# A change to a kernel

A Trainium2 kernel in raw Bass. Each change is traced through the code before it is run; then its result is given, and at the end why.

## The inputs

From the reference program:

~~~python
kernel_name = 'mk_cond_seq_d2_seqx_r8_5b48ae'
~~~

The reference program's inputs, by name, type and shape:

~~~text
x: float32 [32, 128, 128]
cond_1024: float32 [32, 128]
mask_BxSxSx11_ik0: int32 [32, 128, 128, 11]
L0_cond_W_mod: float32 [128, 768]
L0_cond_b_mod: float32 [768]
L0_cond_W_qkv: float32 [128, 3072]
L0_cond_W_out: float32 [1024, 128]
L0_cond_b_out: float32 [128]
L0_cond_W1: float32 [128, 512]
L0_cond_b1: float32 [512]
L0_cond_W2: float32 [512, 128]
L0_cond_b2: float32 [128]
L1_cond_W_self: float32 [128, 256]
L1_cond_b_self: float32 [128]
L1_cond_w_bias: float32 [11]
L1_cond_b_bias: float32 []
L1_cond_Wq: float32 [2, 128, 128]
L1_cond_bq: float32 [2, 128]
L1_cond_Wk: float32 [2, 128, 128]
L1_cond_bk: float32 [2, 128]
L1_cond_Wout: float32 [2, 16, 8, 128]
L1_cond_bout: float32 [2, 128]
~~~

## The kernel

This version passes the check below. Parts that the changes do not touch are left out, as marked.

~~~python
import numpy as np
import concourse.bass as bass
from concourse import mybir
from contextlib import ExitStack
B, T, D = 32, 128, 128
PAIRS = B // 2
HEADS, DH = 16, 64
INNER = HEADS * DH
CHUNKS = INNER // 128
MLP = 512
MCH = MLP // 128
EPS = 1e-5
# ... lines 13 to 18 left out
COLS = 8
BM = 2 * NG
# ... lines 21 to 27 left out
class Kept:
    pass
# ... lines 30 to 32 left out
        self.parts = parts
class Step:
    def __init__(self, half, par):
        self.half, self.par, self.n = half, par, half * 2 + par
# ... lines 37 to 40 left out
def setup_phase(nc, g, a, ctx):
    def sb(name, shape, dt=F32):
        return ctx.enter_context(nc.sbuf_tensor(name, shape, dt))
    def sem(name):
        return ctx.enter_context(nc.semaphore(name))
# ... lines 46 to 78 left out
    FIRST = 2
# ... lines 80 to 106 left out
        for dst, src in kept:
            sp.dma_start(dst, src).then_inc(g.kept_loaded, 16)
    def gpsimd(pool):
        pool.memset(g.ident[:], 0.0).then_inc(ident_steps, 1)
        pool.wait_ge(ident_steps, 1)
        pool.affine_select(out=g.ident[:], in_=g.ident[:], compare_op=ALU.not_equal, fill=1.0, base=0,
                           pattern=[[-1, 128]], channel_multiplier=1).then_inc(ident_steps, 1)
        small = [(b2T[:], a["b2T"]), (b_outT[:], a["b_out"].rearrange("(p o) -> p o", o=1))]
        for dst, src in small:
            pool.dma_start(dst, src).then_inc(small_loaded, 16)
# ... lines 117 to 121 left out
    def scalar(act):
        act.wait_ge(cond_loaded, 16)
        act.activation(sigT[:], cT[:], ACT.Exp, scale=-1.0).then_inc(sig_exp, 1)
        for k in range(4):
            cast(act, k)
    def cast(act, k):
# ... lines 128 to 162 left out
    def split(dve, k):
        n = ORDER[k]
        cols = slice(n * SPLIT, (n + 1) * SPLIT)
        dve.wait_ge(hi_ready, k + 1)
        dve.scalar_tensor_tensor(out=g.wq_lo[:, cols], in0=w_raw[:, cols],
                                 scalar=QSCALE if n < 2 else 1.0,
                                 in1=g.wq_hi[:, cols].bitcast(F32),
                                 op0=ALU.mult, op1=ALU.subtract).then_inc(g.part_split[k], 1)
# ... lines 171 to 176 left out
    def tensor(pe):
        pe.wait_ge(ident_steps, 2)
        multiply_identity(pe, WARM)
        pe.wait_ge(silu_steps, 3)
        make_columns(pe, 0)
# ... lines 182 to 200 left out
def edge_phase(nc, g, ctx):
    def sem(name):
        return ctx.enter_context(nc.semaphore(name))
    TS = T // PAIRS
# ... lines 205 to 220 left out
        at = bass.ds(i * TS, TS) if not isinstance(i, int) else slice(i * TS, i * TS + TS)
        return g.sums[:, which].rearrange("p (j t) -> p j t", j=CELLS // TS)[:, :, at]
    def load(sp, i):
        toks = bass.ds(i * TS, TS) if not isinstance(i, int) else slice(i * TS, i * TS + TS)
        sp.dma_start(raw[:, 0:BM, :].rearrange("p r l -> p (r l)"),
                     adj_p[i][:, :, 0:NG, :].rearrange("b t m l -> t b (m l)")).then_inc(cells_loaded, 16)
        for c in range(ROWCH):
            dst = raw[:, BM + c * TS:BM + c * TS + TS, :].rearrange("p t l -> p (t l)")
            rows = g.adj[8 * c:8 * c + 8, 0:MAIN, toks, :] if c < 4 else g.adj[:, MAIN:NG, toks, :]
            sp.dma_start(dst, rows.rearrange("b m t l -> b m (t l)")).then_inc(cells_loaded, 16)
    def cast(act, i):
# ... lines 232 to 234 left out
    def sum_cells(dve, i):
# ... lines 236 to 241 left out
    def sum_labels(dve, i):
# ... lines 243 to 252 left out
    def make_bias(dve):
        first = slice(0, PAIRS * BM)
# ... lines 255 to 261 left out
    def make_turned_bias(dve):
        first = slice(0, PAIRS * BM)
# ... lines 264 to 268 left out
        for src, at in from_rows(g.bank[0]):
# ... lines 270 to 273 left out
        for src, at in from_rows(g.bank[1]):
# ... lines 275 to 278 left out
    return Programs(load=load, wait_raw_free=wait_raw_free, cast=cast, sum_cells=sum_cells, weigh=weigh, sum_labels=sum_labels,
                    turn_sums=turn_sums, make_bias=make_bias,
                    make_turned_bias=make_turned_bias)
def attention_phase(nc, g, ctx, setup, ffn, graph, edges):
    def sb(name, shape, dt=F32):
        return ctx.enter_context(nc.sbuf_tensor(name, shape, dt))
    def sem(name):
        return ctx.enter_context(nc.semaphore(name))
    x_in = sb("x_in", [128, 2, D])
    x_res = sb("x_res", [128, 2, D])
    gate_cols = sb("gate_cols", [128, 2, 2])
# ... lines 290 to 294 left out
    xhat = sb("xhat", [128, 2, D])
    shsc = sb("shift_scale", [128, 2, 2])
    xT_hi = [sb(f"xT_hi{n}", [128, 2 * T], F32R) for n in range(2)]
    xT_lo = [sb(f"xT_lo{n}", [128, 2 * T], F32R) for n in range(2)]
# ... lines 299 to 307 left out
    oT_hi = sb("oT_hi", [128, CHUNKS, 2, T], F32R)
# ... lines 309 to 326 stand in the diff
            return PROLOGUE
        if n == PAIRS:
# ... lines 329 to 341 stand in the diff
        names = [use[0] for use in uses(s.n)]
        return before + sum(1 for use in uses(s.n)[:names.index(name) + 1] if counted(use))
    x_loaded = sem("x_loaded")
    residual_loaded = sem("residual_loaded")
    x1_stored = g.x1_stored
# ... lines 347 to 350 left out
    xhat_ready = sem("xhat_ready")
# ... lines 352 to 354 left out
    gate_cols_ready = sem("gate_cols_ready")
    turned_back = sem("turned_back")
    shsc_ready = sem("shsc_ready")
# ... lines 358 to 365 stand in the diff
    rsum_ready = sem("rsum_ready")
    p_ready = sem("p_ready")
# ... lines 368 to 374 stand in the diff
    def unit_of(s, half, b):
        return s.n * 4 + (2 * half + b)
# ... lines 377 to 383 left out
        at = bass.ds(s.n * 2, 2) if not isinstance(s.n, int) else slice(2 * s.n, 2 * s.n + 2)
        return g.modT[:, at, which]
    LAST = Step((PAIRS - 1) // 2, (PAIRS - 1) % 2)
    FIRST, BEFORE, DONE = Step(0, 0), Step(-1, 1), Step(PAIRS // 2, 0)
    def run_bodies(eng, body, last_body):
        body(Step(0, 0))
        body(Step(0, 1))
# ... lines 391 to 398 stand in the diff
        eng.dma_start(x_res[:], g.x_p[s.n]).then_inc(residual_loaded, 16)
    def sync(sp):
        def body(s):
# ... lines 402 to 407 stand in the diff
                load_residual(sp, s)
            if more(s, 1):
                edges.parts["wait_raw_free"](sp, s.n + 1)
                edges.parts["load"](sp, s.n + 1)
        load_x(sp, FIRST)
        setup.parts["load_condition"](sp)
        def load_next(sp):
            sp.wait_ge(xhat_ready, 2)
            load_x(sp, Step(0, 1))
        setup.sync(sp, load_next)
        load_residual(sp, FIRST)
        for k in range(6):
            sp.wait_ge(g.part_split[k], 1)
# ... lines 421 to 428 stand in the diff
            pool.wait_ge(ln_stats_made, s.n * 4 + 4)
            pool.tensor_tensor(rstd[:], meanvar[:, :, 1], ln_const[:, 0], ALU.add).then_inc(ln_var_eps, 1)
            pool.wait_ge(ln_var_eps, s.n + 1)
            pool.tensor_tensor(rstd[:], rstd[:], ln_const[:, 1], ALU.pow).then_inc(ln_rstd_made, 1)
        def normalise(s, half, b):
            pool.wait_ge(rsum_ready, unit_of(s, half, b) + 1)
            p = p_of(half, b)
            for grp in range(2):
                heads = slice(4 * grp, 4 * grp + 4)
                pool.tensor_tensor(p[:, heads, :], p[:, heads, :],
                                   p_rsum[:, b, heads].unsqueeze(2).broadcast_to([128, 4, T]),
                                   ALU.mult).then_inc(p_ready, 1)
        def body(s):
            normalise(s, 0, 1)
            if at(s, 1):
                pool.wait_ge(g.kept_loaded, KEPT * 16)
            if more(s, -1):
# ... lines 446 to 451 stand in the diff
        setup.gpsimd(pool)
# ... lines 453 to 455 left out
        rstd_of(FIRST)
        graph.parts["mask_values"](pool)
        normalise(FIRST, 0, 0)
# ... lines 459 to 470 stand in the diff
        def turn_x(s, name, pair):
            pe.wait_ge(xhat_ready, pair.n * 2 + 2)
            wait_empty(pe, s, name)
            dst = work_ps[bank_of(s, name)]
            for b in range(2):
                last = pe.transpose(dst[:, b * T:b * T + T], xhat[:, b, :], g.ident[:])
            last.then_inc(bank_full[bank_of(s, name)], 1)
        def project_qk(s, name, parts=(None, None)):
            c, par = (QK0 + QK1).index(name), (s.par + 1) % 2
            if name == QK0[0]:
                pe.wait_ge(xT_split, s.n * 2 + 4)
            wait_empty(pe, s, name)
            bank = bank_of(s, name)
            for which in range(2):
                dst = work_ps[bank][:, which * 256:which * 256 + 256]
# ... lines 486 to 493 left out
            last.then_inc(bank_full[bank], 1)
        def project_v(s, name):
# ... lines 496 to 501 left out
            dst = work_ps[bank]
# ... lines 503 to 518 left out
        def turn_p(s, half, b):
# ... lines 520 to 545 left out
        def project_out(s, half):
# ... lines 547 to 559 left out
            dst = work_ps[bank][:, 0:2 * T]
# ... lines 561 to 567 left out
        def turn_back(s):
            pe.wait_ge(gated, s.n)
            dst = work_ps[bank_of(s, "out")]
            for b in range(2):
                last = pe.transpose(dst[:, (2 + b) * T:(3 + b) * T], gatedT[:, b, :], g.ident[:])
            last.then_inc(turned_back, 1)
        def body(s):
# ... lines 575 to 596 left out
            if more(s, -1):
                turn_back(s)
            turn_p(s, 1, 0)
            project_qk(s, "qk1a")
            project_v(s, "v1b")
            turn_p(s, 1, 1)
            project_qk(s, "qk1b")
# ... lines 604 to 636 stand in the diff
        setup.parts["stay_awake"](pe)
        pe.wait_ge(xT_split, 2)
# ... lines 639 to 662 left out
    def scalar(act):
# ... lines 664 to 668 left out
        def save_turned(s, half, b):
            name = turn_name(half, b, 1)
            wait_full(act, s, name)
            bank = bank_of(s, name)
            act.activation(pT[b][:, 4:8, :].rearrange("p m t -> p (m t)"), work_ps[bank],
                           ACT.Copy).then_inc(bank_free[bank], 1)
        def exps(s, half, b, first, count):
# ... lines 676 to 683 left out
        def body(s):
# ... lines 685 to 711 left out
            exps(nxt, 0, 0, 3, 2)
            save_turned(s, 1, 1)
            save(s, "qk1b")
            save(s, "qk1c")
            exps(nxt, 0, 0, 5, 2)
            save(s, "qk1d")
# ... lines 718 to 743 stand in the diff
        save(BEFORE, "qk0d")
        setup.parts["cast"](act, 5)
        save(BEFORE, "qk1a")
        save(BEFORE, "qk1b")
        exps(FIRST, 0, 0, 0, 8)
# ... lines 749 to 752 left out
    def vector(dve):
# ... lines 754 to 762 left out
        def ln_apply(s):
            dve.wait_ge(ln_rstd_made, s.n + 1)
            for b in range(2):
                dve.tensor_scalar(xhat[:, b, :], x_in[:, b, :], meanvar[:, b, 0:1], rstd[:, b:b + 1],
                                  ALU.subtract, ALU.mult).then_inc(xhat_ready, 1)
        def modulate(s, name, pair):
# ... lines 769 to 786 left out
        def invert_sums(s, half, b):
            dve.wait_ge(exp_done, unit_of(s, half, b) * 8 + 8)
            dve.reciprocal(p_rsum[:, b, :], p_sum[:, b, :]).then_inc(rsum_ready, 1)
        def save_turned(s, half, b):
            name = turn_name(half, b, 0)
            wait_full(dve, s, name)
            bank = bank_of(s, name)
            dve.tensor_copy(pT[b][:, 0:4, :].rearrange("p m t -> p (m t)"),
                            work_ps[bank]).then_inc(bank_free[bank], 1)
# ... lines 796 to 799 left out
        def save_oT_high(s, half, b):
            at_step, name, bank, src = oT_at(s, half, b)
            wait_full(dve, at_step, name)
            dve.tensor_copy(oT_hi[:, 4 * half:4 * half + 4, b, :], src).then_inc(oT_high, 1)
        def save_oT_low(s, half, b):
            at_step, name, bank, src = oT_at(s, half, b)
            dve.wait_ge(oT_high, unit_of(s, half, b) + 1)
            dve.tensor_tensor(oT_lo[:, 4 * half:4 * half + 4, b, :], src,
                              oT_hi[:, 4 * half:4 * half + 4, b, :].bitcast(F32),
                              ALU.subtract).then_inc(bank_free[bank], 1)
        def split_w_out():
            dve.wait_ge(w_out_high, 1)
            dve.tensor_tensor(g.w_out_lo[:], g.w_out_raw, g.w_out_hi[:].bitcast(F32),
                              ALU.subtract).then_inc(w_out_split, 1)
        def gate(s):
            dve.tensor_copy(gate_cols[:], pair_cols(step_from(s, -1), slice(6, 8))).then_inc(gate_cols_ready, 1)
            dve.wait_ge(gate_cols_ready, s.n)
            wait_full(dve, s, "out")
            src = work_ps[bank_of(s, "out")]
# ... lines 819 to 822 left out
        def residual(s):
            dve.wait_ge(residual_loaded, s.n * 16)
            if not at(s, 1):
                dve.wait_ge(x1_stored, (s.n - 1) * 16)
# ... lines 827 to 829 left out
            dve.tensor_tensor(flat(x1), work_ps[bank][:, 2 * T:4 * T], flat(x_res),
                              ALU.add).then_inc(bank_free[bank], 1)
        def save_v(s, name):
            wait_full(dve, s, name)
            bank = bank_of(s, name)
# ... lines 835 to 840 stand in the diff
                save_oT_high(prev, 1, 1)
            invert_sums(s, 0, 1)
# ... lines 843 to 845 left out
            save_turned(s, 0, 0)
            row_max(s, 1, 1)
            save_turned(s, 0, 1)
# ... lines 849 to 854 stand in the diff
                ln_aggregate()
# ... lines 856 to 861 stand in the diff
            save_oT_low(s, 0, 0)
            save_oT_high(s, 0, 1)
            invert_sums(s, 1, 1)
            row_max(nxt, 0, 0)
            if more(s, -1):
                residual(s)
            save_oT_low(s, 0, 1)
            save_turned(s, 1, 0)
            row_max(nxt, 0, 1)
            save_turned(s, 1, 1)
            edges.parts["sum_cells"](dve, s.n)
            if at(s, 1):
# ... lines 874 to 879 stand in the diff
                split_w_out()
            if at(s, 1):
# ... lines 882 to 887 stand in the diff
            invert_sums(LAST, 0, 1)
            row_max(LAST, 1, 0)
# ... lines 890 to 915 stand in the diff
            bank = bank_of(BEFORE, name)
            dve.tensor_copy(qk_dst(name), work_ps[bank]).then_inc(bank_free[bank], 1)
# ... lines 918 to 920 left out
        part["make_silu"](dve)
        ln_apply(FIRST)
        part["save_columns"](dve, slice(0, 2))
        part["wait_first_columns"](dve)
# ... lines 925 to 946 left out
    def store_last_x1(sp):
        wait_free(sp, DONE, "out")
        sp.dma_start(g.x1_p[PAIRS - 1], x1[:]).then_inc(x1_stored, 16)
    return Programs(sync=sync, gpsimd=gpsimd, tensor=tensor, scalar=scalar, vector=vector,
                    store_last_x1=store_last_x1)
def step_from(s, k):
    return Step(s.half + (s.par + k) // 2, (s.par + k) % 2)
def more(s, k):
    return not isinstance(s.n, int) or 0 <= s.n + k < PAIRS
def at(s, n):
    return isinstance(s.n, int) and s.n == n
def ffn_phase(nc, g, ctx, graph, edges):
    def sb(name, shape, dt=F32):
        return ctx.enter_context(nc.sbuf_tensor(name, shape, dt))
    def sem(name):
        return ctx.enter_context(nc.semaphore(name))
# ... lines 963 to 972 left out
    xhat = sb("f_xhat", [128, 2, D])
    mod_cols = sb("f_mod_cols", [128, 2, 2, COLS])
    gate_cols = sb("f_gate_cols", [128, 2, 2, COLS])
    xT = sb("f_xT", [128, 2, T])
    xT_hi = sb("f_xT_hi", [128, 2 * T], F32R)
    xT_lo = sb("f_xT_lo", [128, 2 * T], F32R)
    hT = g.wide[:, 0:2 * MCH * 2 * T].rearrange("p (n c t) -> p n c t", n=2, c=MCH)
# ... lines 980 to 986 stand in the diff
    x2_stored = g.x2_stored
# ... lines 988 to 992 left out
    xhat_ready = sem("f_xhat_ready")
    mod_cols_ready = sem("f_mod_cols_ready")
    gate_cols_ready = sem("f_gate_cols_ready")
    turned = sem("f_turned")
    modulated = sem("f_modulated")
    xT_split = sem("f_xT_split")
# ... lines 999 to 1001 left out
    gated = sem("f_gated")
# ... lines 1003 to 1009 stand in the diff
            body(Step(r, 0))
            body(Step(r, 1))
        for n in range(PAIRS - 6, stop):
# ... lines 1013 to 1038 stand in the diff
            pool.wait_ge(meanvar_made, s.n * 2 + 2)
            pool.tensor_tensor(rstd[:], meanvar[:, :, 1], ln_const[:, 0], ALU.add).then_inc(var_eps, 1)
            pool.wait_ge(var_eps, s.n + 1)
            pool.tensor_tensor(rstd[:], rstd[:], ln_const[:, 1], ALU.pow).then_inc(rstd_made, 1)
# ... lines 1043 to 1069 stand in the diff
        begin.block_keys(pair(0), 1)
        begin.add_output_bias(pair(0))
        store(pair(PAIRS - 2))
# ... lines 1073 to 1088 stand in the diff
                pe.matmul(dst, g.w1_hi[:, cols], xT_lo[:], start=False, stop=False)
                last = pe.matmul(dst, g.w1_lo[:, cols], xT_hi[:], start=False, stop=True)
            last.then_inc(hid_full, 1)
        def output(s):
            pe.wait_ge(gelu_done, s.n * 4 + 4)
            zero_wait(pe, gated, s.n - 1)
            for c in range(MCH):
                last = pe.matmul(out_ps[s.par], g.w2[:, c, :], hT[:, s.par, c, :],
                                 start=(c == 0), stop=(c == MCH - 1))
            last.then_inc(out_full, 1)
        def turn_back(s):
            pe.wait_ge(gated, s.n + 1)
            zero_wait(pe, x2_ready, s.n)
            for b in range(2):
# ... lines 1103 to 1121 stand in the diff
        begin.turn_x(pair(0))
        hidden(pair(PAIRS - 1), 0)
        begin.self_features(pair(0))
        hidden(pair(PAIRS - 1), 2)
        turn_back(pair(PAIRS - 3))
# ... lines 1127 to 1144 left out
        turn_back(pair(PAIRS - 1))
# ... lines 1146 to 1148 left out
        pe.wait_ge(x2_ready, PAIRS)
# ... lines 1150 to 1156 stand in the diff
                act.activation(hT[:, s.par, c, :], hid_ps[s.par][:, c, :], ACT.Gelu,
                               bias=g.b1T[:, c:c + 1]).then_inc(gelu_done, 1)
        def modulate(s):
            act.wait_ge(mod_cols_ready, s.n + 1)
            act.wait_ge(turned, s.n + 1)
            zero_wait(act, xT_split, s.n * 2)
# ... lines 1163 to 1165 left out
            last.then_inc(modulated, 1)
        def gate(s):
            act.wait_ge(gate_cols_ready, s.n + 1)
            act.wait_ge(out_full, s.n + 1)
            zero_wait(act, turned_back, s.n)
            for b in range(2):
                last = act.activation(gatedT[:, b, :], out_ps[s.par][:, b * T:b * T + T], ACT.Identity,
# ... lines 1173 to 1191 stand in the diff
        gelu(pair(PAIRS - 1), 2)
# ... lines 1193 to 1200 left out
        gate(pair(PAIRS - 1))
        begin.save_selfT(pair(1))
        begin.weights(pair(0), 0)
        begin.save_xT(pair(2))
# ... lines 1205 to 1211 stand in the diff
                dve.bn_stats(stats[:, b, :], x_in[:, s.par, b, :]).then_inc(stats_made, 1)
# ... lines 1213 to 1216 left out
        def normalise(s):
            dve.wait_ge(rstd_made, s.n + 1)
            for b in range(2):
                dve.tensor_scalar(xhat[:, b, :], x_in[:, s.par, b, :], meanvar[:, b, 0:1], rstd[:, b:b + 1],
                                  ALU.subtract, ALU.mult).then_inc(xhat_ready, 1)
        def copy_cols(dst, s, ready):
            at = bass.ds(s.n * 2, 2) if not isinstance(s.n, int) else slice(2 * s.n, 2 * s.n + 2)
            dve.tensor_copy(dst[:, s.par], g.modT[:, at, :]).then_inc(ready, 1)
        def split(s):
            flat = xT[:].rearrange("p b t -> p (b t)")
            dve.wait_ge(modulated, s.n + 1)
            zero_wait(dve, hid_full, s.n * 2)
            dve.tensor_copy(xT_hi[:], flat).then_inc(xT_split, 1)
            dve.wait_ge(xT_split, s.n * 2 + 1)
            dve.tensor_tensor(xT_lo[:], flat, xT_hi[:].bitcast(F32), ALU.subtract).then_inc(xT_split, 1)
        def residual(s):
            flat = lambda t: t[:, s.par].rearrange("p b f -> p (b f)")
            dve.wait_ge(res_loaded[s.par], s.half * 16 + 16)
            zero_wait(dve, x2_stored[s.par], s.half * 16)
            dve.wait_ge(turned_back, s.n + 1)
            dve.tensor_tensor(flat(x2), back_ps, flat(x_res), ALU.add).then_inc(x2_ready, 1)
        def sum_rows(s):
            at = bass.ds(s.n * 2, 2) if not isinstance(s.n, int) else slice(2 * s.n, 2 * s.n + 2)
            dve.wait_ge(x2_ready, s.n + 1)
            dve.reduce_sum(g.nonzero[:, at], x2[:, s.par], AX.X).then_inc(g.rows_summed, 1)
        def test_rows(s):
# ... lines 1243 to 1282 stand in the diff
        begin.save_self(pair(0))
        residual(pair(PAIRS - 3))
        sum_rows(pair(PAIRS - 3))
        test_rows(pair(PAIRS - 3))
        copy_cols(gate_cols, pair(PAIRS - 1), gate_cols_ready)
# ... lines 1288 to 1293 left out
        residual(pair(PAIRS - 2))
        sum_rows(pair(PAIRS - 2))
        test_rows(pair(PAIRS - 2))
        residual(pair(PAIRS - 1))
# ... lines 1298 to 1308 stand in the diff
        return ctx.enter_context(nc.sbuf_tensor(name, shape, dt))
    def sem(name):
        return ctx.enter_context(nc.semaphore(name))
    def sems(name):
        return [sem(f"{name}{n}") for n in range(2)]
    HC = 128 // NG
# ... lines 1315 to 1363 left out
    max_ready = sem("g_max_ready")
    shifted = sem("g_shifted")
    exp_done = sem("g_exp_done")
# ... lines 1367 to 1378 left out
    def run_bodies(eng, body):
        for n in range(4):
            body(Step(n // 2, n % 2))
        with eng.Fori(2, PAIRS // 2 - 2) as r:
            body(Step(r, 0))
            body(Step(r, 1))
        for n in range(PAIRS - 4, PAIRS + 1):
            body(Step(n // 2, n % 2))
# ... lines 1387 to 1389 left out
        bank = (g.bank[0], turns_ps)[b] if at(s, PAIRS - 1) else vo_ps
# ... lines 1391 to 1394 left out
        at = s.n * BM + b * NG
        return slice(at, at + NG) if isinstance(s.n, int) else bass.ds(at, NG)
    def mask_values(pool):
        pool.memset(v_mask[:], 1.0).then_inc(mask_steps, 1)
        pool.wait_ge(mask_steps, 1)
        steps = 1
        for c in range(GCH):
            heads = min(HC, GH - c * HC)
            part = v_mask[:, c * HC:c * HC + heads, :]
# ... lines 1404 to 1409 left out
    def set_constants(dve):
# ... lines 1411 to 1420 left out
    def sync(sp):
        def load(s):
            sp.dma_start(x_in[:, s.par], g.x2_p[s.n]).then_inc(x_loaded[s.par], 16)
            sp.dma_start(q_row[:, s.par],
                         g.rows_p[s.n].partition_broadcast(128)).then_inc(q_row_loaded[s.par], 16)
        def load_res(s):
            sp.dma_start(x_res[:, s.par], g.x2_p[s.n]).then_inc(res_loaded[s.par], 16)
        def store(s):
# ... lines 1429 to 1458 left out
    def gpsimd(pool, steps=False):
# ... lines 1460 to 1499 left out
    def tensor(pe, steps=False):
# ... lines 1501 to 1584 left out
        def body(s):
            here, nxt, second = more(s, 0), more(s, 1), more(s, 2)
# ... lines 1587 to 1625 left out
    def scalar(act, steps=False):
# ... lines 1627 to 1668 left out
        def body(s):
            here, nxt, second = more(s, 0), more(s, 1), more(s, 2)
# ... lines 1671 to 1694 left out
    def vector(dve, steps=False):
# ... lines 1696 to 1730 left out
        def invert_sums(s, b):
            dve.wait_ge(out_full, unit_count(s, b))
            dve.reciprocal(r_sum[:, b], out_ps[:, :, :, GD]).then_inc(r_sum_ready, 1)
# ... lines 1734 to 1790 left out
def build(nc, a):
    with ExitStack() as ctx:
        def sb(name, shape, dt=F32):
            return ctx.enter_context(nc.sbuf_tensor(name, shape, dt))
# ... lines 1795 to 1803 left out
        g.ident = sb("ident", [128, 128])
# ... lines 1805 to 1810 left out
        g.late_blocks = sb("late_blocks", [128, 2 * 2 * 2 * GH * NG])
# ... lines 1812 to 1834 left out
        g.w1_split = ctx.enter_context(nc.semaphore("w1_split"))
        g.x1_stored = ctx.enter_context(nc.semaphore("x1_stored"))
# ... lines 1837 to 1841 left out
        g.bank = [ctx.enter_context(nc.psum_tensor(f"banks{n}", [128, 1024], F32)) for n in range(4)]
        setup = setup_phase(nc, g, a, ctx)
        edges = edge_phase(nc, g, ctx)
        graph = graph_phase(nc, g, ctx, edges)
        ffn = ffn_phase(nc, g, ctx, graph, edges)
# ... lines 1847 to 1906 left out
~~~

## The check

Each version is built for the chip and then run in the instruction-level simulator with its race detector on. The run must end, and the outputs must be finite and agree with the reference within bounds. A version can fail by a data race, a semaphore race, a deadlock, NaN or inf, wrong values, a read of memory that it has not written, or a refusal by the build. The simulator fills memory that was never written with NaN and refuses most reads of bytes that still belong to an earlier tile. The race detector takes semaphore waits and drains, with what follows from them, as order. Queue order serves between TensorE's matmuls and transposes, except in the row-tile case below; on another engine it does not order a compute instruction's write after an earlier compute instruction's read, whatever the distance. It also counts as data races, when nothing orders them, two engines on one PSUM bank and 32-partition quadrant, reads included; two matmuls from different row tiles of one tiling mode into one bank and quadrant; and two Pool instructions in which different Q7 cores both read or both write the same 16 partitions, the cores being counted from each operand's start partition. A wait on an engine's compute instruction covers its earlier compute instructions. Most reads of SBUF or PSUM bytes last written under another tensor's name are refused, padding included.

## Change 1, to the kernel above

~~~diff
--- before.py
+++ after.py
@@ -309,18 +309,19 @@
     oT_lo = sb("oT_lo", [128, CHUNKS, 2, T], F32R)
     x1 = sb("x1", [128, 2, D])
     s_ps = [g.bank[n][:].rearrange("p (e j k) -> p e j k", e=2, j=4) for n in range(2)]
-    A, B_, C, D_ = range(4)
-    work_ps = [g.bank[2][:, 0:512], g.bank[3][:, 0:512], g.bank[3][:, 512:1024], g.bank[2][:, 512:1024]]
+    A, B_, C, D_, E = range(5)
+    work_ps = [g.bank[2][:, 0:512], g.bank[3][:, 0:512], g.bank[3][:, 512:1024], g.bank[2][:, 512:1024],
+               g.bank[1][:, 512:1024]]
     PROLOGUE = (("xt0", B_), ("qk0a", C), ("qk0b", A), ("qk0c", B_), ("qk0d", C), ("qk1a", A), ("qk1b", B_),
                 ("v0a", C), ("qk1c", A), ("qk1d", C), ("v0b", A), ("xt", B_))
     BODY = (("pv_e0", A), ("pv_e1", D_), ("tp_e00", C), ("tp_e01", A), ("qk0a", B_), ("qk0b", D_), ("tp_e10", C),
             ("tp_e11", A), ("v1a", B_), ("qk0c", D_), ("out", C), ("qk0d", A),
             ("pv_o0", B_), ("pv_o1", D_), ("tp_o00", A), ("tp_o01", B_), ("qk1a", C), ("v1b", D_), ("tp_o10", A),
             ("tp_o11", B_), ("qk1b", C), ("qk1c", D_), ("xt", B_), ("qk1d", A), ("v0a", D_), ("v0b", C))
-    LAST_BODY = (("pv_e0", A), ("pv_e1", D_), ("tp_e00", C), ("tp_e01", A), ("v1a", B_), ("v1b", D_), ("tp_e10", C),
-                 ("tp_e11", A), ("out", C), ("pv_o0", B_), ("pv_o1", D_), ("tp_o00", A), ("tp_o01", B_),
-                 ("tp_o10", A), ("tp_o11", B_))
-    AFTER = (("out", C), ("pv_e0", D_), ("pv_e1", A))
+    LAST_BODY = (("pv_e0", A), ("pv_e1", D_), ("tp_e00", C), ("tp_e01", A), ("v1a", B_), ("v1b", D_), ("out", C),
+                 ("tp_e10", A), ("tp_e11", B_), ("pv_o0", D_), ("pv_o1", A), ("tp_o00", B_), ("tp_o01", E),
+                 ("tp_o10", C), ("tp_o11", D_))
+    AFTER = (("pv_e0", B_), ("pv_e1", A), ("out", C))
     QK0, QK1 = ("qk0a", "qk0b", "qk0c", "qk0d"), ("qk1a", "qk1b", "qk1c", "qk1d")
     def uses(n):
         if n < 0:
@@ -329,13 +330,15 @@
             return AFTER
         if n == PAIRS - 1:
             return LAST_BODY
-        absent = ("pv_e0", "pv_e1", "out") if n == 0 else ("xt",) if n == PAIRS - 2 else ()
+        if n == PAIRS - 2:
+            return tuple(("fed" if use[0] == "xt" else use[0], use[1]) for use in BODY)
+        absent = ("pv_e0", "pv_e1", "out") if n == 0 else ()
         return tuple(use for use in BODY if use[0] not in absent)
     def bank_of(s, name):
         return dict(uses(s.n) if isinstance(s.n, int) else BODY)[name]
     def count_to(s, name, freed):
         bank = bank_of(s, name)
-        counted = lambda use: use[1] == bank and not (freed and use[0] in ("xt0", "xt"))
+        counted = lambda use: use[1] == bank and use[0] != "fed" and not (freed and use[0] in ("xt0", "xt"))
         if not isinstance(s.n, int):
             return (s.n - 1) * sum(1 for use in BODY if counted(use)) + count_to(Step(0, 1), name, freed)
         before = sum(1 for n in range(-1, s.n) for use in uses(n) if counted(use))
@@ -358,8 +361,8 @@
     xT_modulated = sem("xT_modulated")
     xT_split = sem("xT_split")
     gated = sem("gated")
-    bank_full = [sem(f"bank_full{n}") for n in range(4)]
-    bank_free = [sem(f"bank_free{n}") for n in range(4)]
+    bank_full = [sem(f"bank_full{n}") for n in range(5)]
+    bank_free = [sem(f"bank_free{n}") for n in range(5)]
     scores_ready = sem("scores_ready")
     max_ready = sem("max_ready")
     exp_done = sem("exp_done")
@@ -368,7 +371,7 @@
     def wait_free(eng, s, name):
         eng.wait_ge(bank_free[bank_of(s, name)], count_to(s, name, True))
     def wait_empty(eng, s, name):
-        mine = 0 if name in ("xt0", "xt") else 1
+        mine = 0 if name in ("xt0", "xt", "fed") else 1
         zero_wait(eng, bank_free[bank_of(s, name)], count_to(s, name, True) - mine)
     def wait_full(eng, s, name):
         eng.wait_ge(bank_full[bank_of(s, name)], count_to(s, name, False))
@@ -391,8 +394,9 @@
         with eng.Fori(1, PAIRS // 2 - 1) as r:
             body(Step(r, 0))
             body(Step(r, 1))
-        body(Step(PAIRS // 2 - 1, 0))
+        body(step_from(LAST, -1))
         last_body()
+    F0, F1, F2, F3 = (Step(n // 2, n % 2) for n in range(4))
     def load_x(eng, s):
         eng.dma_start(x_in[:], g.x_p[s.n]).then_inc(x_loaded, 16)
     def load_residual(eng, s):
@@ -402,6 +406,11 @@
             if more(s, 2):
                 sp.wait_ge(xhat_ready, s.n * 2 + 4)
                 load_x(sp, step_from(s, 2))
+            if at(s, PAIRS - 2):
+                sp.wait_ge(x1_stored, (PAIRS - 3) * 16)
+                fed = ffn.parts["sync_steps"](sp)
+                fed.load(F0)
+                fed.load(F1)
             if more(s, -1):
                 wait_free(sp, s, "out")
                 sp.dma_start(g.x1_p[s.n - 1], x1[:]).then_inc(x1_stored, 16)
@@ -421,8 +430,10 @@
         edges.parts["load"](sp, 0)
         setup.parts["wait_rows"](sp)
         def last_body():
-            ffn.parts["load_first"](sp)
+            fed = ffn.parts["sync_steps"](sp)
+            fed.load_next(F2)
             body(LAST)
+            fed.load_next(F3)
         run_bodies(sp, body, last_body)
     def gpsimd(pool):
         def rstd_of(s):
@@ -446,6 +457,10 @@
                 edges.parts["weigh"](pool, s.n - 1)
             if more(s, 2):
                 rstd_of(step_from(s, 2))
+            if at(s, PAIRS - 2):
+                fed = ffn.parts["pool_steps"](pool)
+                fed.set_constants()
+                fed.rstd_of(F0)
             normalise(s, 1, 0)
             normalise(s, 1, 1)
             normalise(step_from(s, 1), 0, 0)
@@ -459,12 +474,15 @@
         rstd_of(Step(0, 1))
         setup.parts["store_rows"](pool)
         def last_body():
+            fed = ffn.parts["pool_steps"](pool)
             normalise(LAST, 0, 1)
             edges.parts["weigh"](pool, PAIRS - 2)
-            ffn.parts["rstd_first"](pool)
+            fed.rstd_of(F1)
             normalise(LAST, 1, 0)
             normalise(LAST, 1, 1)
-            ffn.parts["rstd_second"](pool)
+            fed.rstd_of(F2)
+            fed.load_first_residuals()
+            fed.rstd_of(F3)
             edges.parts["weigh"](pool, PAIRS - 1)
         run_bodies(pool, body, last_body)
     def tensor(pe):
@@ -604,33 +622,45 @@
             project_qk(s, "qk1c")
             if more(s, 2):
                 turn_x(s, "xt", step_from(s, 2))
+            if at(s, PAIRS - 2):
+                wait_empty(pe, s, "fed")
+                ffn.parts["tensor_steps"](pe).turn(F0, work_ps[bank_of(s, "fed")][:, 0:2 * T])
             project_qk(s, "qk1d")
             project_v(s, "v0a")
             project_v(s, "v0b")
         def last_body():
             prev = step_from(LAST, -1)
+            fed = ffn.parts["tensor_steps"](pe)
             probs_v(prev, 1, 0)
             probs_v(prev, 1, 1)
             scores(LAST, 1, 0)
             scores(LAST, 1, 1)
             turn_p(LAST, 0, 0)
+            fed.wait_split(F0)
             project_v(LAST, "v1a")
             project_v(LAST, "v1b")
-            turn_p(LAST, 0, 1)
             project_out(LAST, 0)
             project_out(LAST, 1)
+            turn_p(LAST, 0, 1)
+            pe.wait_ge(g.w1_split, 1)
+            pe.wait_ge(exp_done, unit_of(LAST, 1, 0) * 8 + 8)
+            fed.hidden(F0, 0)
             probs_v(LAST, 0, 0)
             probs_v(LAST, 0, 1)
             turn_back(LAST)
-            pe.wait_ge(g.w1_split, 1)
-            pe.wait_ge(exp_done, unit_of(LAST, 1, 0) * 8 + 8)
-            ffn.parts["turn_first"](pe)
+            pe.wait_ge(exp_done, unit_of(LAST, 1, 1) * 8 + 8)
+            fed.turn(F1, fed.turn_ps(F1))
+            fed.hidden(F0, 2)
             turn_p(LAST, 1, 0)
-            project_out(DONE, 0)
             turn_p(LAST, 1, 1)
+            fed.hidden(F1, 0)
             probs_v(LAST, 1, 0)
             probs_v(LAST, 1, 1)
+            fed.hidden(F1, 2)
+            project_out(DONE, 0)
             project_out(DONE, 1)
+            fed.turn(F2, fed.turn_ps(F2))
+            fed.output(F0)
             turn_back(DONE)
         setup.tensor(pe)
         turn_x(BEFORE, "xt0", FIRST)
@@ -718,26 +748,34 @@
             exps(nxt, 0, 0, 7, 1)
             exps(nxt, 0, 1, 0, 8)
         def last_body():
+            fed = ffn.parts["scalar_steps"](act)
             save(step_from(LAST, -1), "v0b")
             exps(LAST, 1, 0, 0, 2)
             save_turned(LAST, 0, 0)
             save(LAST, "v1a")
             exps(LAST, 1, 0, 2, 2)
             save(LAST, "v1b")
+            exps(LAST, 1, 0, 4, 4)
+            exps(LAST, 1, 1, 0, 2)
             save_turned(LAST, 0, 1)
-            exps(LAST, 1, 0, 4, 4)
-            exps(LAST, 1, 1, 0, 8)
+            exps(LAST, 1, 1, 2, 6)
             ffn.parts["load_gelu"](act)
-            edges.parts["cast"](act, PAIRS - 1)
+            fed.gelu(F0, 0)
+            fed.modulate(F1)
+            fed.gelu(F0, 2)
             save_turned(LAST, 1, 0)
             save_turned(LAST, 1, 1)
+            fed.gelu(F1, 0)
             for b in range(2):
                 at_step, name = weighted_at(LAST, 1, b)
                 wait_full(act, at_step, name)
                 act.activation(oT_hi[:, 4:8, b, :],
                                work_ps[bank_of(at_step, name)].rearrange("p (c t) -> p c t", c=4),
                                ACT.Copy).then_inc(oT_high, 1)
-            ffn.parts["modulate_first"](act)
+            edges.parts["cast"](act, PAIRS - 1)
+            fed.gelu(F1, 2)
+            fed.modulate(F2)
+            fed.gate(F0)
         setup.scalar(act)
         save(BEFORE, "qk0b")
         setup.parts["cast"](act, 4)
@@ -835,6 +873,7 @@
             dve.tensor_copy(v_dst(name), work_ps[bank]).then_inc(bank_free[bank], 1)
         def body(s):
             prev, nxt, second = step_from(s, -1), step_from(s, 1), step_from(s, 2)
+            fed = ffn.parts["vector_steps"](dve) if at(s, PAIRS - 2) else None
             if more(s, -1):
                 save_oT_high(prev, 1, 0)
                 save_oT_low(prev, 1, 0)
@@ -849,6 +888,8 @@
             if more(s, 2):
                 ln_moments(second)
                 wait_moments(second)
+            if fed:
+                fed.moments(F0)
             if more(s, -1):
                 edges.parts["sum_labels"](dve, s.n - 1)
             if more(s, 2):
@@ -856,6 +897,9 @@
             invert_sums(s, 1, 0)
             if more(s, 2):
                 ln_apply(second)
+            if fed:
+                fed.normalise(F0)
+                fed.copy_mod_cols(F0)
             if more(s, -1):
                 gate(s)
             save_oT_high(s, 0, 0)
@@ -874,6 +918,8 @@
                 graph.parts["set_constants"](dve)
             if more(s, 2):
                 modulate(s, "xt", second)
+            if fed:
+                fed.modulate_here(F0, work_ps[bank_of(s, "fed")][:, 0:2 * T])
             save_v(s, "v0a")
             invert_sums(nxt, 0, 0)
             if at(s, 0):
@@ -882,6 +928,7 @@
                 setup.parts["split_w1"](dve)
         def last_body():
             prev = step_from(LAST, -1)
+            fed = ffn.parts["vector_steps"](dve)
             save_oT_high(prev, 1, 0)
             save_oT_low(prev, 1, 0)
             save_oT_high(prev, 1, 1)
@@ -890,26 +937,34 @@
             save_oT_low(prev, 1, 1)
             save_turned(LAST, 0, 0)
             row_max(LAST, 1, 1)
-            save_turned(LAST, 0, 1)
-            ffn.parts["moments_first"](dve)
+            fed.moments(F1)
             edges.parts["sum_labels"](dve, PAIRS - 2)
             invert_sums(LAST, 1, 0)
-            ffn.parts["normalise_first"](dve)
             gate(LAST)
+            save_turned(LAST, 0, 1)
+            fed.normalise(F1)
+            fed.copy_mod_cols(F1)
+            invert_sums(LAST, 1, 1)
             save_oT_high(LAST, 0, 0)
             save_oT_low(LAST, 0, 0)
-            invert_sums(LAST, 1, 1)
             save_oT_high(LAST, 0, 1)
             save_oT_low(LAST, 0, 1)
             residual(LAST)
+            fed.split(F1)
             save_turned(LAST, 1, 0)
-            edges.parts["sum_cells"](dve, PAIRS - 1)
             save_turned(LAST, 1, 1)
+            fed.moments(F2)
+            fed.copy_mod_cols(F2)
             save_oT_low(LAST, 1, 0)
             save_oT_low(LAST, 1, 1)
-            ffn.parts["split_first"](dve)
+            fed.normalise(F2)
+            fed.moments(F3)
+            fed.copy_gate_cols(F0)
+            edges.parts["sum_cells"](dve, PAIRS - 1)
             gate(DONE)
+            fed.split(F2)
             residual(DONE)
+            fed.normalise(F3)
         part = setup.parts
         def save_first_qk(name):
             wait_full(dve, BEFORE, name)
@@ -980,7 +1035,7 @@
     gatedT = sb("f_gatedT", [128, 2, T])
     table_seen = sb("f_table_seen", [128, 1])
     hid_ps = [g.bank[n][:].rearrange("p (c t) -> p c t", c=MCH) for n in range(2)]
-    first_turn_ps, next_turn_ps = g.bank[0][:, 0:2 * T], g.bank[2][:, 0:2 * T]
+    second_turn_ps, next_turn_ps = g.bank[1][:, 0:2 * T], g.bank[2][:, 0:2 * T]
     back_ps = g.bank[2][:, 512:512 + 2 * D]
     out_ps = [g.bank[3][:, 512 * n:512 * n + 2 * T] for n in range(2)]
     x_loaded, res_loaded = sems("f_x_loaded"), sems("f_res_loaded")
@@ -1003,7 +1058,8 @@
     turned_back = sem("f_turned_back")
     x2_ready = sem("f_x2_ready")
     tables_loaded = sem("f_tables_loaded")
-    def run_bodies(eng, body, start=0, stop=PAIRS + 2):
+    FED = 2
+    def run_bodies(eng, body, start=FED, stop=PAIRS + 2):
         for n in range(start, 4):
             body(Step(n // 2, n % 2))
         with eng.Fori(2, PAIRS // 2 - 3) as r:
@@ -1013,26 +1069,27 @@
             body(Step(n // 2, n % 2))
     pair = lambda n: Step(n // 2, n % 2)
     def turn_ps(s):
-        return first_turn_ps if at(s, 0) else next_turn_ps
-    def sync(sp, store_last_x1=None, first=False):
+        return second_turn_ps if at(s, 1) else next_turn_ps
+    def sync(sp, store_last_x1=None, steps=False):
         def load_x(s):
             sp.dma_start(x_in[:, s.par], g.x1_p[s.n]).then_inc(x_loaded[s.par], 16)
+        def load_next(s):
+            sp.wait_ge(xhat_ready, step_from(s, -2).n * 2 + 2)
+            if at(s, PAIRS - 1):
+                sp.wait_ge(g.x1_stored, PAIRS * 16)
+            load_x(s)
         def body(s):
-            if more(s, 4):
-                sp.wait_ge(xhat_ready, step_from(s, 2).n * 2 + 2)
-                if at(step_from(s, 4), PAIRS - 1):
-                    sp.wait_ge(g.x1_stored, PAIRS * 16)
-                load_x(step_from(s, 4))
-        if first:
-            sp.wait_ge(g.x1_stored, 2 * 16)
-            load_x(Step(0, 0))
-            load_x(Step(0, 1))
-            return
+            if more(s, 4) and not at(s, 0):
+                load_next(step_from(s, 4))
+        if steps:
+            begin = Kept()
+            begin.load, begin.load_next = load_x, load_next
+            return begin
         sp.wait_ge(g.x1_stored, (PAIRS - 1) * 16)
-        body(Step(-1, 0))
+        load_next(pair(4))
         store_last_x1(sp)
-        run_bodies(sp, body, start=-1)
-    def gpsimd(pool, part=None):
+        run_bodies(sp, body, start=1)
+    def gpsimd(pool, steps=False):
         def load_res(s):
             pool.dma_start(x_res[:, s.par], g.x1_p[s.n]).then_inc(res_loaded[s.par], 16)
         def rstd_of(s):
@@ -1043,27 +1100,26 @@
         def store(s):
             pool.wait_ge(x2_ready, s.n + 1)
             pool.dma_start(g.x2_p[s.n], x2[:, s.par]).then_inc(x2_stored[s.par], 16)
-        def body(s):
-            if more(s, 2) and not at(s, -1):
-                rstd_of(step_from(s, 2))
-            if more(s, -2):
-                store(step_from(s, -2))
-                if more(s, 0):
-                    if at(s, PAIRS - 1):
-                        pool.wait_ge(g.x1_stored, PAIRS * 16)
-                    load_res(s)
-        if part == "second":
-            rstd_of(Step(0, 1))
-            return
-        if part == "first":
+        def set_constants():
             pool.memset(ln_const[:, 0], EPS).then_inc(ln_const_set, 1)
             pool.memset(ln_const[:, 1], -0.5).then_inc(ln_const_set, 1)
             pool.wait_ge(ln_const_set, 2)
-            rstd_of(Step(0, 0))
-            return
-        pool.wait_ge(g.x1_stored, (PAIRS - 1) * 16)
-        load_res(Step(0, 0))
-        load_res(Step(0, 1))
+        def load_first_residuals():
+            pool.wait_ge(g.x1_stored, (PAIRS - 1) * 16)
+            load_res(pair(0))
+            load_res(pair(1))
+        def body(s):
+            if more(s, 2):
+                rstd_of(step_from(s, 2))
+            store(step_from(s, -2))
+            if at(s, PAIRS - 1):
+                pool.wait_ge(g.x1_stored, PAIRS * 16)
+            load_res(s)
+        if steps:
+            begin = Kept()
+            begin.set_constants, begin.rstd_of = set_constants, rstd_of
+            begin.load_first_residuals = load_first_residuals
+            return begin
         run_bodies(pool, body, stop=PAIRS)
         begin = graph.parts["pool_steps"](pool)
         begin.block_keys(pair(0), 0)
@@ -1073,16 +1129,18 @@
         store(pair(PAIRS - 1))
         begin.block_keys(pair(1), 0)
         begin.block_keys(pair(1), 1)
-    def tensor(pe, first=False):
-        def turn(s):
+    def tensor(pe, steps=False):
+        def turn(s, dst):
             pe.wait_ge(xhat_ready, s.n * 2 + 2)
             zero_wait(pe, modulated, s.n)
             for b in range(2):
-                last = pe.transpose(turn_ps(s)[:, b * T:b * T + T], xhat[:, b, :], g.ident[:])
+                last = pe.transpose(dst[:, b * T:b * T + T], xhat[:, b, :], g.ident[:])
             last.then_inc(turned, 1)
+        def wait_split(s):
+            pe.wait_ge(xT_split, s.n * 2 + 2)
         def hidden(s, first):
             if first == 0:
-                pe.wait_ge(xT_split, s.n * 2 + 2)
+                wait_split(s)
             for c in range(first, first + 2):
                 dst, cols = hid_ps[s.par][:, c, :], slice(c * 128, c * 128 + 128)
                 pe.matmul(dst, g.w1_hi[:, cols], xT_hi[:], start=True, stop=False)
@@ -1103,19 +1161,17 @@
                 last = pe.transpose(back_ps[:, b * D:b * D + D], gatedT[:, b, :], g.ident[:])
             last.then_inc(turned_back, 1)
         def body(s):
-            if more(s, 0):
-                hidden(s, 0)
+            hidden(s, 0)
             if more(s, 1):
-                turn(step_from(s, 1))
-            if more(s, 0):
-                hidden(s, 2)
-            if more(s, -2):
-                turn_back(step_from(s, -2))
-            if more(s, -1):
-                output(step_from(s, -1))
-        if first:
-            turn(Step(0, 0))
-            return
+                turn(step_from(s, 1), turn_ps(step_from(s, 1)))
+            hidden(s, 2)
+            turn_back(step_from(s, -2))
+            output(step_from(s, -1))
+        if steps:
+            begin = Kept()
+            begin.turn, begin.hidden, begin.output = turn, hidden, output
+            begin.turn_ps, begin.wait_split = turn_ps, wait_split
+            return begin
         run_bodies(pe, body, stop=PAIRS - 1)
         begin = graph.parts["tensor_steps"](pe)
         pe.wait_ge(modulated, PAIRS)
@@ -1150,7 +1206,7 @@
     def load_table(act, func, inc):
         act.wait_ge(g.kept_loaded, KEPT * 16)
         act.activation(table_seen[:], g.b1T[:, 0:1], func).then_inc(inc, 1)
-    def scalar(act, first=False):
+    def scalar(act, steps=False):
         def gelu(s, first):
             act.wait_ge(hid_full, s.n * 2 + (first // 2 + 1))
             for c in range(first, first + 2):
@@ -1173,19 +1229,17 @@
                                       scale=gate_cols[:, s.par, b, 4:5], bias=gate_cols[:, s.par, b, 5:6])
             last.then_inc(gated, 1)
         def body(s):
-            if more(s, 0):
-                gelu(s, 0)
+            gelu(s, 0)
             if more(s, 1):
                 modulate(step_from(s, 1))
-            if more(s, 0):
-                gelu(s, 2)
+            gelu(s, 2)
             if at(s, PAIRS - 2):
                 begin.save_xT(pair(0))
-            if more(s, -1):
-                gate(step_from(s, -1))
-        if first:
-            modulate(Step(0, 0))
-            return
+            gate(step_from(s, -1))
+        if steps:
+            begin = Kept()
+            begin.gelu, begin.modulate, begin.gate = gelu, modulate, gate
+            return begin
         begin = graph.parts["scalar_steps"](act)
         run_bodies(act, body, stop=PAIRS - 1)
         gelu(pair(PAIRS - 1), 0)
@@ -1205,7 +1259,7 @@
         begin.save_k(pair(1))
         begin.save_q(pair(1))
         begin.copy_keys(pair(1))
-    def vector(dve, part=None):
+    def vector(dve, steps=False):
         def moments(s):
             dve.wait_ge(x_loaded[s.par], s.half * 16 + 16)
             for b in range(2):
@@ -1243,40 +1297,40 @@
             at = bass.ds(s.n * 2, 2) if not isinstance(s.n, int) else slice(2 * s.n, 2 * s.n + 2)
             dve.wait_ge(g.rows_summed, s.n + 1)
             dve.tensor_scalar(g.nonzero[:, at], g.nonzero[:, at], 0.0, None, ALU.not_equal).then_inc(g.rows_tested, 1)
+        def modulate_here(s, src):
+            dve.wait_ge(mod_cols_ready, s.n + 1)
+            dve.wait_ge(turned, s.n + 1)
+            for b in range(2):
+                last = dve.tensor_scalar(src[:, b * T:b * T + T], src[:, b * T:b * T + T], mod_cols[:, s.par, b, 3:4],
+                                         mod_cols[:, s.par, b, 2:3], ALU.mult, ALU.add)
+            last.then_inc(modulated, 1)
+            dve.wait_ge(modulated, s.n + 1)
+            dve.tensor_copy(xT_hi[:], src).then_inc(xT_split, 1)
+            dve.wait_ge(xT_split, s.n * 2 + 1)
+            dve.tensor_tensor(xT_lo[:], src, xT_hi[:].bitcast(F32), ALU.subtract).then_inc(xT_split, 1)
         def body(s):
-            if more(s, 2) and not at(s, -1):
+            if more(s, 2):
                 moments(step_from(s, 2))
-            if more(s, 1) and not at(s, 0):
+            if more(s, 1):
                 copy_cols(mod_cols, step_from(s, 1), mod_cols_ready)
-            if more(s, -1):
-                copy_cols(gate_cols, step_from(s, -1), gate_cols_ready)
-            if more(s, -2):
-                residual(step_from(s, -2))
+            copy_cols(gate_cols, step_from(s, -1), gate_cols_ready)
+            residual(step_from(s, -2))
             if more(s, 1):
                 split(step_from(s, 1))
-            if more(s, -2):
-                sum_rows(step_from(s, -2))
+            sum_rows(step_from(s, -2))
             if more(s, 2):
                 normalise(step_from(s, 2))
-            if more(s, -2):
-                test_rows(step_from(s, -2))
-            if at(s, 1):
+            test_rows(step_from(s, -2))
+            if at(s, 3):
                 edges.parts["sum_labels"](dve, PAIRS - 1)
             if at(s, PAIRS - 6):
                 edges.parts["make_bias"](dve)
-        if part == "moments":
-            moments(Step(0, 0))
-            return
-        if part == "normalise":
-            normalise(Step(0, 0))
-            copy_cols(mod_cols, Step(0, 0), mod_cols_ready)
-            moments(Step(0, 1))
-            return
-        if part == "split":
-            split(Step(0, 0))
-            normalise(Step(0, 1))
-            copy_cols(mod_cols, Step(0, 1), mod_cols_ready)
-            return
+        if steps:
+            begin = Kept()
+            begin.moments, begin.normalise, begin.split, begin.modulate_here = moments, normalise, split, modulate_here
+            begin.copy_mod_cols = lambda s: copy_cols(mod_cols, s, mod_cols_ready)
+            begin.copy_gate_cols = lambda s: copy_cols(gate_cols, s, gate_cols_ready)
+            return begin
         run_bodies(dve, body, stop=PAIRS - 1)
         begin = graph.parts["vector_steps"](dve)
         copy_cols(gate_cols, pair(PAIRS - 2), gate_cols_ready)
@@ -1298,11 +1352,9 @@
         sum_rows(pair(PAIRS - 1))
         test_rows(pair(PAIRS - 1))
     return Programs(sync=sync, gpsimd=gpsimd, tensor=tensor, scalar=scalar, vector=vector,
-                    rstd_first=lambda pool: gpsimd(pool, "first"), rstd_second=lambda pool: gpsimd(pool, "second"),
-                    load_first=lambda sp: sync(sp, first=True),
-                    turn_first=lambda pe: tensor(pe, True), modulate_first=lambda act: scalar(act, True),
-                    split_first=lambda dve: vector(dve, "split"), moments_first=lambda dve: vector(dve, "moments"),
-                    normalise_first=lambda dve: vector(dve, "normalise"),
+                    sync_steps=lambda sp: sync(sp, steps=True), pool_steps=lambda pool: gpsimd(pool, True),
+                    tensor_steps=lambda pe: tensor(pe, True), scalar_steps=lambda act: scalar(act, True),
+                    vector_steps=lambda dve: vector(dve, True),
                     load_gelu=lambda act: load_table(act, ACT.Gelu, tables_loaded))
 def graph_phase(nc, g, ctx, edges):
     def sb(name, shape, dt=F32):
~~~

### Trace

1. Hunks in order.
- Attention tables: new bank E (`g.bank[1][:, 512:1024]`), LAST_BODY and AFTER reordered, "xt" of step PAIRS-2 renamed "fed" and left out of the counts, `bank_full` and `bank_free` grow to 5.
- `run_bodies`: `Step(PAIRS // 2 - 1, 0)` becomes `step_from(LAST, -1)`, the same step. F0 to F3 are named.
- sync and gpsimd: x loads and rstd steps of FFN pairs 2 and 3 and the first residual loads, of pairs 0 and 1, move into attention.
- tensor, scalar, vector: turn, hidden, gelu, modulate, gate, split and moments of F0 to F3 interleave with the last steps. F0 is modulated on VectorE.
- FFN: bodies start at FED = 2, step factories replace the `first=` flags, `modulate_here` is new, and `sum_labels(PAIRS - 1)` moves from 1 to 3.

2. Do the table orders match TensorE order? PAIRS is 16. LAST_BODY per bank: A: pv_e0, tp_e01, tp_e10, pv_o1. B: v1a, tp_e11, tp_o00. C: tp_e00, out, tp_o10. D: pv_e1, v1b, pv_o0, tp_o11. E: tp_o01. TensorE issues probs_v(prev), turn_p(0,0), v1a, v1b, project_out, turn_p(0,1), probs_v(LAST,0,·), turn_p(1,0), turn_p(1,1), probs_v(LAST,1,·), project_out(DONE). That gives the same sequence per bank, followed by AFTER's B, A, C. E has count 1 for full and 0 for empty, so `wait_full` is met by one increment.

3. "fed" uses B. `wait_empty` has mine = 0, so it waits for all counted B uses (qk0a, v1a, pv_o0, tp_o01, tp_o11 of step 14) to be freed. `turn` increments `turned`, not `bank_full`, which agrees with the exclusion. The next B use is v1a of LAST, and `fed.wait_split(F0)` stands before it: xT_split >= 2 is the last read of that PSUM by VectorE. Ordered.

4. `modulate_here`: in-place `tensor_scalar` on PSUM, fp32, with SBUF pointer scalars. Then a copy to xT_hi and a subtract with one PSUM and one SBUF tensor. The Trainium skill forbids only two PSUM tensor inputs. The second write increments `modulated`, and the wait on it covers the first. xT_split reaches 2, as split(F1) expects (it waits for 3 between its halves). The column order 3 and 2 cannot be checked against lines 1163-1165, which are left out.

5. Banks 0 and 1 still hold scores. Does hidden(F0,0) overwrite them? `pe.wait_ge(exp_done, unit_of(LAST, 1, 0) * 8 + 8)` precedes it, and the second such wait precedes turn(F1) into bank 1 columns 0:256 and tp_o01 into E. The exponentials follow the row maxima, so VectorE's reads have ended too.

6. hidden(F1,0) overwrites the turned F1. It waits xT_split >= 4, and split(F1) waits `modulated` 2, which is ScalarE's read. hidden(F1,2) overwrites E with no wait of its own. Before it, probs_v(LAST,1,0) consumes pT[0], whose half 4:8 is ScalarE's copy out of E. Its wait line is among lines 520-545, left out, but that data dependence is untouched by the change. gelu on columns 0:512 and matmul on 512:1024 are different 2 KiB banks.

7. turn(F2) goes to A and output(F0) to B, both just used by AFTER's pv uses. turn(F2) waits xhat_ready 6. normalise(F2) stands on VectorE after `save_oT_low(LAST, 1, 0)` and `(1, 1)`, so the wait covers those reads, and ScalarE's oT_high copies precede them. This closes both banks. output(F1), in body(2), writes C, which residual(DONE) reads. turn(F3) before it waits xhat_ready 8, and normalise(F3) follows residual(DONE).

8. Single FFN buffers. xhat: normalise(F1) follows modulate_here's wait on `turned`; normalise(F2) follows split(F1), and normalise(F3) follows split(F2), each behind `modulated`. meanvar: moments(F3) directly follows normalise(F2), which reads meanvar. Could the aggregate write overtake that read? bn_stats increments `stats_made` after normalise(F2), and a wait on it covers the earlier instruction. The aggregate lines 1213-1216 are left out, but they consume stats and need that wait. rstd: Pool's rstd_of(F3) waits meanvar_made 8, past normalise(F2).

9. x_in: load_next(F2) waits xhat_ready 2 and load_next(F3) waits 4, so the old contents are read. In `ffn.sync`, pair 4 waits 6, and body(1) loads pair 5 at 8. body(0)'s load is replaced by `load_next(pair(4))`; none is doubled. SP at step 14 waits x1_stored 13*16, and 13 stores were issued through step 13.

10. Softmax statistics. `invert_sums(LAST, 1, 0)` lost save_turned(0,1) in front of it. Is Pool's read of p_rsum[:, 0] for unit (0,0) finished? exp_done of (1,0) includes exponentials issued after ScalarE's `save_turned(LAST, 0, 0)`, which needed heads 4:8 normalised and turned. Finished. `invert_sums(LAST, 1, 1)` moved earlier: normalise(F1) in front of it waits rstd_made 4 // 2 = 2, and Pool issues rstd_of(F1) after normalise(LAST,0,1). Ordered.

11. Cycles. VectorE split(F1) needs hid_full 2 and modulated 2. TensorE reaches turn(F1) and hidden(F0,2) after turn_back(LAST), whose gate stands earlier on VectorE. ScalarE's gelu(F0,0) needs hidden(F0,0), issued after turn_p(0,1), whose saves by ScalarE precede gelu. turn_p(1,1) into C needs residual(LAST), before split(F1). hidden(F1,0) needs split(F1), which waits on none of TensorE's later work. moments(F3) needs SP's load after the store of x1[14], thus residual(LAST), which is earlier. Pool's load_first_residuals needs that same store. cast(15) comes before sum_cells(15), and ScalarE's preceding copies need probs_v only. gate(DONE) needs project_out, and split(F2) needs modulate(F2) after turn(F2), all issued before turn_back(DONE). No cycle appears.

12. FFN bodies. From n = 2: gelu(2) writes hT[par 0] after hid_full 5, which follows output(F0) on TensorE. hidden(2) overwrites bank 0 after output(F0)'s gelu_done 4. xT_split 6 comes from split(F2). copy_mod(3), copy_gate(1), residual(0), store(0) and load_res(2) continue the counts. mod_cols par 0 is rewritten for F2 after modulate_here's waited completion. sum_labels(15) at body 3 follows Pool's weigh(15).

13. hT sits in `g.wide`, and gelu(F0) now writes it before cast(15) and before the last probs_v. The other users of `g.wide` are in omitted lines, so no fault can be shown. The weight splits seen in print run by step 1 and are long done. Two semaphores per new bank is small growth, though the total is not printed.

14. Weighing: every printed reuse closes on a wait. The riskiest new access is hidden(F1,2) and tp_o01 sharing E's bank after the scores; the `exp_done` wait for unit (LAST,1,1) closes its start, and probs_v(LAST,1,0)'s need of pT[0] closes its end. The forecast is a pass, with the unseen aliases of `g.wide` as the remainder.

Verdict before the run: it passes the check (chance of passing: 80 in 100).

### Result

The version failed with a data race.

~~~text
RaceCondition: Single-core race (core 0)
WRITE(late_blocks) without proper synchronization with prior op READ(late_blocks) which is PE instruction #2881, but this WRITE is only synchronized with PE instructions through #2856.
Prior Instruction I-2656 :  PE Matmult wait:S[bank_free0]>=110 out=[dt.float32@banks2_set:[[1024, 128], [1, 128]]] in=[dt.float32@ident_set:[[128, 128], [1, 128]], dt.float32@late_blocks_set+1024:[[2560, 128], [1, 128]]] start_tensor_calc=True stop_tensor_calc=True is_transpose=True tile_size=(128, 128) tile_position=(0, 0) 
Current Instruction I-4477 : ACT Activation wait:S[max_ready]>=64 out=[dt.float32@late_blocks_set+1024:[[2560, 128], [1, 128]], dt.float32@p_sum_set+8:[[16, 128], [1, 1]]] in=[dt.float32@banks1_set:[[1024, 128], [1, 128]], dt.float32@neg_max_set+8:[[16, 128], [1, 1]], 1, 0] func=ActivationFunctionType.Exp  update:S[exp_done]++1
~~~

## Trying a fix

ScalarE's Exp I-4477 writes `late_blocks` from element 1024 while TensorE's transpose, #2881, may still read it. Its `max_ready` wait of 64 makes the writer `exps(LAST, 1, 1, 0, 2)`. Bank A has 4 frees in the prologue, 6 in step 0 and 98 in steps 1 to 14; `pv_e0` and `tp_e01` of LAST make 110. The reader is therefore `tp_e10`, the start of `turn_p(LAST, 0, 1)`. Likely `p_of` gives both halves of b = 1 one buffer. The change put the first two exponentials before `save_turned(LAST, 0, 1)`, whose wait for `tp_e11` covers those reads; the row maximum follows only scores, issued earlier. A repair can order all eight exponentials after that wait. Moving them behind the existing save restores this without a new semaphore.

~~~diff
--- before.py
+++ after.py
@@ -757,7 +757,6 @@
             save(LAST, "v1b")
             exps(LAST, 1, 0, 4, 4)
-            exps(LAST, 1, 1, 0, 2)
             save_turned(LAST, 0, 1)
-            exps(LAST, 1, 1, 2, 6)
+            exps(LAST, 1, 1, 0, 8)
             ffn.parts["load_gelu"](act)
             fed.gelu(F0, 0)
~~~

The save waits on `tp_e11`, the last transposes of `turn_p(LAST, 0, 1)`, so every read of the shared buffer ends before the first exponential. Nothing TensorE, VectorE or Pool must do before that turn needs unit (LAST,1,1), so no cycle appears, and `exp_done` keeps its counts. The exponentials of (LAST,1,0) keep their earlier order. The remaining risk is a second fault hidden behind this one, above all an alias of `g.wide` in left-out lines. Chance of passing: 77 in 100.

The patched version passed the check.

The run confirms that the printed order no longer races in the simulator; the patched version was not run on a chip. The patch cures the fault. It gives up issuing the first two unit (LAST,1,1) exponentials ahead of the save, and keeps `exps(LAST, 1, 0, 4, 4)` ahead of the save. That both halves share one buffer was marked likely, since `p_of` is left out; the message bears it out, for the half-0 transpose reads `late_blocks` from element 1024 and the half-1 Exp writes it from the same element.

## Why change 1 failed

The deciding rule is the check's own: a write must be ordered, by waits or drains and what follows from them, after another engine's earlier read of the same bytes. The passing kernel had it because `save_turned(LAST, 0, 1)` stood before all eight exponentials, and its `wait_full` covered TensorE through the transposes.

A chip is exposed too: the Trainium skill's architecture page says engines run in parallel and synchronise only through semaphores, so half-1 exponentials may replace half-0 probabilities before they are turned (not run).

The trace in hindsight. No step visited the split of `exps(LAST, 1, 1, 0, 8)` into two calls around `save_turned(LAST, 0, 1)`. Step 1 names the interleaving only in general terms. Step 5 asks whether the scores in PSUM are read before being overwritten, and leaves open whether the exponentials' destination is free. Step 10 tests `p_rsum` and the moved `invert_sums`, though Pool's `p = p_of(half, b)` shows that the probabilities carry half and b too. Step 14's "every printed reuse closes on a wait" therefore took this buffer as closed without a test.

The `exps` lines around the unchanged line `save_turned(LAST, 0, 1)`, set against TensorE's new order of `project_out` before `turn_p(LAST, 0, 1)`, were the place to look. The bank sequences of step 2, the store count of step 9 and the `p_rsum` argument of step 10 hold; the patched version leaves them as they are.

To carry over. When a producer is moved ahead of another instruction on its own engine, check whether that instruction's wait was also what released the producer's destination buffer from another engine's earlier reads or writes.
